# A change to a kernel

A Trainium2 kernel in Tile for eight cores. Each change is traced through the code before it is run; then its result is given, and at the end why.

## The inputs

From the reference program:

~~~python
kernel_name = 'mk_conv_seq_d2_conv_nchw192_914bc8'
~~~

The reference program's inputs, by name, type and shape, before any split over the cores:

~~~text
x: bfloat16 [8, 192, 64, 64]
L0_conv_ln_w: bfloat16 [192]
L0_conv_ln_b: bfloat16 [192]
L0_conv_in_proj_w: bfloat16 [384, 192]
L0_conv_conv_w: bfloat16 [192, 1, 3, 3]
L0_conv_conv_b: bfloat16 [192]
L0_conv_x_proj_w: bfloat16 [4, 20, 192]
L0_conv_dt_proj_w: bfloat16 [4, 192, 12]
L0_conv_dt_proj_b: bfloat16 [4, 192]
L0_conv_A_log: bfloat16 [4, 192, 4]
L0_conv_Ds: bfloat16 [4, 192]
L0_conv_out_norm_w: bfloat16 [192]
L0_conv_out_norm_b: bfloat16 [192]
L0_conv_out_proj_w: bfloat16 [192, 192]
L1_conv_g_w: bfloat16 [96, 192]
L1_conv_g_b: bfloat16 [96]
L1_conv_theta_w: bfloat16 [96, 192]
L1_conv_theta_b: bfloat16 [96]
L1_conv_phi_w: bfloat16 [96, 192]
L1_conv_phi_b: bfloat16 [96]
L1_conv_W_w: bfloat16 [192, 96]
L1_conv_W_b: bfloat16 [192]
~~~

## The kernel

This version passes the check below. Parts that the changes do not touch are left out, as marked.

~~~python
from contextlib import ExitStack
import ml_dtypes
import numpy as np
from concourse import mybir
from concourse.kernels.custom_comms.mesh import tile_mesh_allgather_device
BF = mybir.dt.bfloat16
F32 = mybir.dt.float32
I32 = mybir.dt.int32
AF = mybir.ActivationFunctionType
OP = mybir.AluOpType
AX = mybir.AxisListType
ET = mybir.EngineType
SLOTS = [0, 2, 1, 3]
S_MAX, S_MIN = 1e36, 1e-25
def input_shard_spec():
    return {"x": (("core_a", "core_b", "hbm"), None, None, None)}
def _consts():
    c = {}
    c["ident"] = np.eye(128)
    c["ones"] = np.ones((128, 256)) / 192.0
    rep = np.zeros((128, 4, 128))
    for s in range(4):
# ... lines 23 to 59 left out
def kernel(tc, ins, outs):
# ... lines 61 to 63 left out
    W = {
# ... lines 65 to 70 left out
    P = top.enter_context(tc.sbuf_pool(name="pers", bufs=1))
    PS = top.enter_context(tc.psum_pool(name="psb", bufs=2))
    PB = top.enter_context(tc.psum_pool(name="pbp", bufs=1))
    PSY = top.enter_context(tc.psum_pool(name="psy", bufs=2))
    turn = {"n": 0, "of": 3}
    def big():
        turn["n"] += 1
        return (PB if turn["n"] % turn["of"] == 2 else PS).tile([128, 1024], F32, name="big", tag="big")
    cs_ = _consts()
    call = np.concatenate([cs_[k] for k in cs_], axis=1).astype(bf)
    ctile = P.tile([128, call.shape[1]], BF, name="consts")
    C = {}
# ... lines 83 to 92 left out
    uA = P.tile([128, 4096], BF, name="uA")
    uB = P.tile([128, 2048], BF, name="uB")
    xdbl = P.tile([128, 4096], BF, name="xdbl")
    zdram = nc.dram_tensor("zscratch", [6, 128, 1024], BF)
    wx = P.tile([128, 2, 128], BF, name="wx")
    wth = P.tile([128, 2, 96], BF, name="wth")
    wph = P.tile([128, 2, 96], BF, name="wph")
    wg = P.tile([128, 2, 96], BF, name="wg")
    wwT = P.tile([128, 192], BF, name="wwT")
    wdt = P.tile([128, 6, 4, 32], BF, name="wdt")
    V1 = P.tile([128, 56], F32, name="V1")
    Aneg = P.tile([128, 24], F32, name="Aneg")
    VA = P.tile([128, 2, 8], F32, name="VA")
    VAb = P.tile([128, 2, 8], BF, name="VAb")
    V3 = P.tile([96, 2], F32, name="V3")
    V3b = P.tile([96, 2], BF, name="V3b")
    eps = P.tile([128, 1], F32, name="eps")
    rbias = P.tile([128, 2], F32, name="rbias")
    ibias = P.tile([128, 2], F32, name="ibias")
    zbias = P.tile([128, 6], F32, name="zbias")
    dsum = P.tile([128, 2], F32, name="dsum")
    wow = P.tile([128, 6, 192], BF, name="wow")
    wob = P.tile([128, 6, 192], BF, name="wob")
    dselA = P.tile([128, 128], BF, name="dselA")
    dselB = P.tile([128, 2, 64], BF, name="dselB")
    def full_mm(os_, w, cs, rAs, rB, hs=(0, 1)):
        for o, rA in zip(os_, rAs):
            mm(o, w[:, 0, cs], rA, start=True, stop=False)
        for o, h in zip(os_, hs):
            hr = slice(64 * h, 64 * h + 64)
            mm(o, w[hr, 1, cs], rB[hr, :], start=False, stop=True)
    def halves(p):
        return [p[:, 0:512], p[:, 512:1024]]
    ysball = P.tile([128, 6144], BF, name="ysball")
    ysb = [ysball[:, 1024 * j : 1024 * j + 1024] for j in range(6)]
    xhA = [ysball[:, 2048 + 1024 * i : 3072 + 1024 * i].rearrange("p (h l) -> p h l", h=2) for i in range(4)]
    xhB_ = P.tile([128, 2048], BF, name="xhB")
    xhB = [xhB_[:, 512 * i : 512 * i + 512] for i in range(4)]
    win = P.tile([128, 2, 384], BF, name="win")
    xdram = nc.dram_tensor("xscratch", [2, 4, 4, 4096], BF)
    QB = top.enter_context(tc.sbuf_pool(name="bc", bufs=1))
    Bs = [QB.tile([128, 4096], BF, name=f"B{s}") for s in range(4)]
    Cs = [QB.tile([128, 4096], BF, name=f"C{s}") for s in range(4)]
    QD = top.enter_context(tc.sbuf_pool(name="dt", bufs=2))
# ... lines 137 to 139 left out
    def rowv(t):
        return t.rearrange("p (a h w) -> p h w a", a=2, w=32)
    def colv(t):
        return t.rearrange("p (a h b w) -> p b w a h", a=2, b=2, w=32)
    def order(t, s, c):
        par, q = (c // 4) ^ (s % 2), c % 4
        if s < 2:
            return t[:, 2048 * par + 512 * q : 2048 * par + 512 * q + 512]
        return colv(t)[:, par, 8 * q : 8 * q + 8]
    def xd(s, c):
        return order(xdbl[:], s, c)
    def bc_pe(s, w, c2, copy):
        p = big()
        for e in range(2):
            mm(p[:, 512 * e : 512 * e + 512], selbc[:, 2 * s + w, :], xd(s, 2 * c2 + e), start=True, stop=True)
        copy((Bs, Cs)[w][s][:, 1024 * c2 : 1024 * c2 + 1024], p[:])
    def to_dram(ss):
        for s in ss:
            k = SLOTS[s]
            src = (xdbl if s < 2 else xdV)[32 * k + 12 : 32 * k + 20, :]
            for f in range(2):
                a = f ^ (s % 2)
                nc.sync.dma_start(
                    out=xdram[:, s, :, 2048 * f : 2048 * f + 2048], in_=src[:, 2048 * a : 2048 * a + 2048]
                )
    def bc(s, w, g=None):
        for n in range(4):
            o, i = (Bs, Cs)[w][s][32 * n : 32 * n + 32, :], xdram[w, s, n : n + 1, :].to_broadcast([32, 4096])
            if g is not None:
                o, i = (t.rearrange("p (f l) -> p f l", f=2)[:, :, 1024 * g : 1024 * g + 1024] for t in (o, i))
            nc.sync.dma_start(out=o, in_=i)
    with tc.sbuf_pool(name="pre1", bufs=1) as Q1, tc.sbuf_pool(name="pre", bufs=2) as Q:
# ... lines 172 to 186 left out
        nc.vector.memset(eps[:], 1e-5)
        nc.scalar.dma_start(out=ctile[:, 0:384], in_=nc.inline_tensor(call[:, 0:384].copy(), name="cst")[:, :])
        cst = nc.inline_tensor(call[:, 384:].copy(), name="cst2")
        S2 = Q1.tile([8, 256], BF, name="S2")
        nc.gpsimd.dma_start(out=S2[0:1, 0:192], in_=W["ln_w"].rearrange("(o c) -> o c", o=1))
# ... lines 192 to 203 left out
        cw_r = Q1.tile([128, 2, 9], BF, name="cw_r")
# ... lines 205 to 210 left out
        t_x = Q1.tile([128, 256], BF, name="t_x")
        t_dt = Q1.tile([128, 2, 4, 32], BF, name="t_dt")
        S1 = Q1.tile([56, 128], BF, name="S1")
        AL = Q1.tile([56, 128], BF, name="AL")
        cwf = Q1.tile([128, 2, 9], F32, name="cwf")
        padA = Q1.tile([128, 66, 66], BF, name="padA")
        padB = Q1.tile([128, 34, 66], BF, name="padB")
# ... lines 218 to 249 left out
        def tr(o, i):
            n = i.shape[0]
            nc.tensor.transpose(o, i, ident[0:n, 0:n])
        def small():
            return PSY.tile([128, 512], F32, name="sm", tag="y")
        def put(t, rows, dst, col, dup=nc.vector.tensor_copy, evac=nc.vector.tensor_copy):
            dup(t[0:rows, 192:256], t[0:rows, 128:192])
            pb = small()[:].bitcast(BF)
            tr(pb[:, 0:rows], t[0:rows, 0:128])
            tr(pb[:, 128 : 128 + rows], t[0:rows, 128:256])
            evac(
                dst[:, :, col : col + rows], pb[:, 0:256].rearrange("p (s m) -> p s m", s=2)[:, :, 0:rows]
            )
# ... lines 263 to 265 left out
        def M(i):
            p = big()
            full_mm(halves(p), ones, allm, [xAh[:, h, 512 * i : 512 * i + 512] for h in range(2)], xB[:, 512 * i : 512 * i + 512])
            mub[i] = Q.tile([128, 2, 512], BF, name="mub")
            nc.scalar.copy(mub[i][:].rearrange("p h c -> p (h c)"), p[:])
        def S(i):
            cA[i] = Q.tile([128, 2, 512], BF, name="cA", bufs=3)
            cB[i] = Q.tile([128, 512], BF, name="cB", bufs=3)
            sA[i] = Q.tile([128, 2, 512], BF, name="sA")
            sB[i] = Q.tile([128, 512], BF, name="sB")
            for h in range(2):
                hr = slice(64 * h, 64 * h + 64)
                nc.vector.tensor_tensor(cB[i][hr, :], xB[hr, 512 * i : 512 * i + 512], mub[i][hr, h, :], OP.subtract)
            nc.gpsimd.tensor_tensor(sB[i][:], cB[i][:], cB[i][:], OP.mult)
            nc.vector.tensor_tensor(cA[i][:], xAh[:, :, 512 * i : 512 * i + 512], mub[i][:], OP.subtract)
            nc.vector.tensor_tensor(sA[i][:], cA[i][:], cA[i][:], OP.mult)
        def V(i):
            p = big()
            full_mm(halves(p), ones, allm, [sA[i][:, 0, :], sA[i][:, 1, :]], sB[i])
            lv = Q.tile([128, 1024], F32, name="lv")
            rsd[i] = Q.tile([128, 2, 512], BF, name="rs")
            nc.scalar.activation(lv[:], p[:], AF.Ln, bias=eps[:])
            nc.scalar.activation(rsd[i][:].rearrange("p h c -> p (h c)"), lv[:], AF.Exp, scale=-0.5)
        def H(i):
            nc.vector.tensor_tensor(xhA[i], cA[i][:], rsd[i][:], OP.mult)
            for h in range(2):
                hr = slice(64 * h, 64 * h + 64)
                nc.vector.tensor_tensor(xhB[i][hr, :], cB[i][hr, :], rsd[i][hr, h, :], OP.mult)
# ... lines 294 to 311 left out
        def halo():
            pb = small()
            full_mm([pb[0:64, 0:64]], win, slice(128, 192), [xhA[0][:, 1, 0:64]], xhB[0][:, 0:64], (1,))
            full_mm([pb[64:128, 0:64]], win, slice(128, 192), [xhA[3][:, 0, 448:512]], xhB[3][:, 448:512], (0,))
            nc.vector.tensor_scalar(padB[0:64, 33, 1:65], pb[0:64, 0:64], ibias[0:64, 1:2], None, OP.add)
            nc.vector.tensor_scalar(padB[64:128, 0, 1:65], pb[64:128, 0:64], ibias[64:128, 1:2], None, OP.add)
        def vecs(r):
            nc.vector.tensor_copy(S2[0:r, 192:256], S2[0:r, 128:192])
            pb = small()[:].bitcast(BF)
            tr(pb[:, 0:r], S2[0:r, 0:128])
            tr(pb[:, 8 : 8 + r], S2[0:r, 128:256])
            nc.vector.tensor_copy(VAb[:, :, 0:r], pb[:, 0:16].rearrange("p (a b) -> p a b", a=2)[:, :, 0:r])
            nc.vector.tensor_copy(VA[:, :, 0:r], VAb[:, :, 0:r])
        def w_in(m, eng=nc.vector):
            if m < 2:
                put(t_in[m], 128, winr, 128 * m)
            else:
                put(t_in[m], 128, winr, 128 * m, nc.gpsimd.tensor_copy, nc.scalar.copy)
            ms = slice(128 * m, 128 * m + 128)
            for s in range(2):
                eng.tensor_scalar(win[:, s, ms], winr[:, s, ms], VA[:, s, 0:1], None, OP.mult)
# ... lines 333 to 345 left out
        def w_zrep():
            t = wzrep
            for s in range(2):
                nc.gpsimd.tensor_copy(
                    t[:, s], winr[:, s, 192:384].rearrange("p (j d) -> p j d", j=6).unsqueeze(2).to_broadcast([128, 6, 4, 32])
                )
        def b_z():
            t = wzrep
            p = small()
            for j in range(6):
                mm(p[:, j : j + 1], t[:, 0, j].rearrange("p q d -> p (q d)"), VAb[:, 0, 1:2], start=j == 0, stop=False, skip_group_check=True)
            for j in range(6):
                mm(p[:, j : j + 1], t[0:64, 1, j].rearrange("p q d -> p (q d)"), VAb[0:64, 1, 1:2], start=False, stop=j == 5, skip_group_check=True)
            nc.scalar.copy(zbias[:], p[:, 0:6])
        def taps(a):
            for t9 in range(9):
                nc.gpsimd.tensor_scalar(diag[:, a, t9, :], ident[:], cwf[:, a, t9 : t9 + 1], None, OP.mult)
        def w_x():
            put(t_x, 128, wx, 0, nc.gpsimd.tensor_copy, nc.scalar.copy)
        def w_dt():
            pb = small()[:].bitcast(BF)
            tr(pb[:, 0:128], t_dt[:, 0, :, :].rearrange("p k r -> p (k r)"))
            tr(pb[:, 128:192], t_dt[0:64, 1, :, :].rearrange("p k r -> p (k r)"))
            for s, k in enumerate(SLOTS):
                rs = slice(32 * k, 32 * k + 32)
                nc.scalar.copy(wdt[rs, :, s, :], pb[rs, 0:192].rearrange("p (j d) -> p j d", j=6))
        def w_a():
            nc.gpsimd.tensor_copy(
                S1[32:56, :].rearrange("p (n d) -> p n d", n=4), AL[32:56, :].rearrange("p (d n) -> p n d", n=4)
            )
            pb = small()[:].bitcast(BF)
            tr(pb[:, 0:56], S1[:])
            nc.scalar.copy(V1[:], pb[:, 0:56])
            nc.scalar.activation(Aneg[:], V1[:, 32:56], AF.Exp)
            nc.vector.tensor_scalar(Aneg[:], Aneg[:], -1.0, -1.0e36, OP.mult, OP.max)
        def w_vec():
            pb = small()[:].bitcast(BF)
            tr(pb[0:96, 0:2], S3)
            nc.scalar.copy(V3b[:], pb[0:96, 0:2])
            nc.gpsimd.tensor_copy(V3[:], V3b[:])
            pb = small()[:].bitcast(BF)
            tr(pb[0:96, 0:128], t_w[:, 0, :])
            tr(pb[0:96, 128:192], t_w[0:64, 1, :])
            nc.scalar.copy(wwT[0:96, :], pb[0:96, 0:192])
        def w_q(m):
            put(t_q[m], 96, (wth, wph, wg)[m], 0, nc.gpsimd.tensor_copy, nc.scalar.copy)
        def w_rb():
            for a in range(2):
                p = small()
                if a == 0:
                    mm(p[:, 0:1], wwT[0:96, 0:128], V3b[:, 1:2], start=True, stop=True)
                else:
                    for h in range(2):
                        mm(p[64 * h : 64 * h + 64, 0:1], wwT[0:96, 128:192], V3b[:, 1:2], start=True, stop=True)
                nc.scalar.activation(rbias[:, a : a + 1], p[:, 0:1], AF.Identity, bias=VA[:, a, 3:4])
        def w_d():
            nc.vector.reduce_sum(dsum[:], VA[:, :, 4:8], axis=AX.X)
            nc.gpsimd.tensor_scalar(dselA[:], ident[:], dsum[:, 0:1], None, OP.mult)
            nc.gpsimd.tensor_scalar(dselB[:].rearrange("p h c -> p (h c)"), ident[:], dsum[:, 1:2], None, OP.mult)
        def w_copies():
            for a, rows in ((0, 128), (1, 64)):
                nc.gpsimd.tensor_copy(
                    wo_t[a][0:rows],
                    t_or[0:rows, a, :].rearrange("c (j d) -> c j d", j=6).unsqueeze(2).to_broadcast([rows, 6, 4, 32]),
                )
# ... lines 411 to 424 left out
        def unrow(dst, r0, nr, v, a):
            nc.scalar.activation(
                dst[:].rearrange("p (a h w) -> p a h w", a=2, w=32)[:, :, r0 : r0 + nr, :],
                v.rearrange("p r (w a) -> p a r w", a=2),
                AF.Silu,
                bias=VA[:, a, 2:3],
            )
        def conv(a, c2, es=(0, 1)):
# ... lines 433 to 449 left out
        def conv_ew(eng, a, r0, nr):
            pad = (padA, padB)[a]
            acc = Q1.tile([128, nr, 64], F32, name=f"acc{a}{r0}")
            for t9 in range(9):
                dy, dx = divmod(t9, 3)
                w, v = cwf[:, a, t9 : t9 + 1], pad[:, r0 + dy : r0 + dy + nr, dx : dx + 64]
                if t9 == 0:
                    eng.tensor_scalar(acc[:], v, w, None, OP.mult)
                else:
                    eng.scalar_tensor_tensor(acc[:], v, w, acc[:], OP.mult, OP.add)
            return acc
        def silu_ew(a, r0, nr, acc):
            unrow((uA, uB)[a], r0, nr, acc[:], a)
        def xproj(c2):
# ... lines 464 to 468 left out
            for e in range(2):
                c0 = 1024 * e + 512 * (c2 % 2)
                mm(p[:, 512 * e : 512 * e + 512], wx[hr, 1, :], uB[hr, c0 : c0 + 512], start=False, stop=True)
            nc.scalar.copy(
                xdbl[:].rearrange("p (a l) -> p a l", a=2)[:, :, 512 * c2 : 512 * c2 + 512],
                p[:].rearrange("p (a l) -> p a l", a=2),
            )
        def col_order(c2):
            for b in range(2):
                nc.vector.tensor_copy(
                    xdV[:].rearrange("p (b w a h) -> p b w a h", b=2, a=2, h=32)[:, b, :, :, 8 * c2 : 8 * c2 + 8],
                    colv(xdbl[:])[:, b, :, :, 8 * c2 : 8 * c2 + 8],
                )
# ... lines 482 to 518 left out
        aB = conv_ew(nc.vector, 1, 16, 16)
        aA2 = conv_ew(nc.vector, 0, 56, 8)
        fill += [w_x, w_dt]
        conv(0, 0)
        fill += [lambda: w_in(2, nc.gpsimd), w_vec, lambda: (w_zrep(), w_q(0)), lambda: w_q(1), lambda: w_q(2)]
        fill += [lambda: w_out(0), lambda: w_out(1), w_rb, b_z]
        conv(1, 0)
        conv(0, 1)
        silu_ew(0, 40, 8, aA)
        xproj(0)
        conv(0, 2, (0,))
        silu_ew(1, 16, 16, aB)
        xproj(1)
        for w in range(2):
            for c2 in (0, 2):
                bc_pe(0, w, c2, nc.vector.tensor_copy)
        col_order(0)
        col_order(1)
        conv(0, 3, (0,))
        silu_ew(0, 56, 8, aA2)
        xproj(2)
        xproj(3)
        to_dram((0, 1))
        col_order(2)
        col_order(3)
    with tc.sbuf_pool(name="scan", bufs=2) as Q:
        dts, dtus = {}, {}
        units = []
        for j in range(6):
            for s in range(4):
                for n, g in enumerate((1, 0) if s % 2 else (0, 1)):
                    units.append((j, s, g, n))
        NU = len(units)
        NPE = 4
        zt = {}
        def zgate(j):
            p = big()
            cs = slice(192 + 32 * j, 224 + 32 * j)
            for half in range(2):
                for c in range(2):
                    for q in range(4):
                        i, h = 2 * (q % 2) + c, q // 2
                        o = p[32 * q : 32 * q + 32, 512 * c : 512 * c + 512]
                        hr = slice(64 * h, 64 * h + 64)
                        if half == 0:
                            mm(o, win[:, 0, cs], xhA[i][:, h, :], start=True, stop=False)
                        else:
                            mm(o, win[hr, 1, cs], xhB[i][hr, :], start=False, stop=True)
            z = Q.tile([128, 2048], BF, name="cbd", bufs=1)
            t, zb = z[:, 0:1024], z[:, 1024:2048]
            nc.scalar.activation(zb, p[:], AF.Identity, bias=zbias[:, j : j + 1])
            nc.scalar.activation(t, zb, AF.Tanh, scale=0.5)
            zt[j] = t, zb
        def zmul(j):
            t, zb = zt[j]
            nc.vector.scalar_tensor_tensor(t, t, 1.0, zb, OP.add, OP.mult)
            nc.sync.dma_start(out=zdram[j], in_=t)
        def soft(j, c2):
            if c2 == 0:
                dts[j] = QD.tile([128, 4096], BF, name="dt")
            p = big()
            for e in range(2):
                for s in range(4):
                    o = p[32 * s : 32 * s + 32, 512 * e : 512 * e + 512]
                    mm(o, wdt[:, j, s, :], xd(s, 2 * c2 + e), start=True, stop=True)
            nc.scalar.activation(
                dts[j][:, 1024 * c2 : 1024 * c2 + 1024], p[:], AF.Softplus, bias=V1[:, 12 + j : 13 + j]
            )
        def u_order(j, c2):
            p = big()
            for e in range(2):
                c = 2 * c2 + e
                q = c % 4
                for s in range(4):
                    o = p[32 * s : 32 * s + 32, 512 * e : 512 * e + 512]
                    par = (c // 4) ^ (s % 2)
                    if j < 4:
                        mm(o, ua[:, j, 0:32], order(uA[:], s, c), start=True, stop=True)
                    elif s < 2:
                        c0 = 1024 * par + 512 * (q % 2)
                        mm(o, ub[:, q // 2, j - 4, 0:32], uB[:, c0 : c0 + 512], start=True, stop=True)
                    else:
                        pv = o.rearrange("p (w a h) -> p w a h", a=2, h=32)
                        for hh in range(2):
                            mm(
                                pv[:, :, :, 16 * hh : 16 * hh + 16],
                                ub[:, hh, j - 4, 0:32],
                                colv(uB[:])[:, par, 8 * q : 8 * q + 8],
                                start=hh == 0,
                                stop=hh == 1,
                                skip_group_check=True,
                            )
            return p
        def u4(j, c2):
            if c2 == 0:
                dtus[j] = QD.tile([128, 4096], BF, name="dtu")
            nc.scalar.copy(dtus[j][:, 1024 * c2 : 1024 * c2 + 1024], u_order(j, c2)[:])
        def dtu0(c2, j=0):
            if c2 == 0:
                dtus[j] = QD.tile([128, 4096], BF, name="dtu")
            cs = slice(1024 * c2, 1024 * c2 + 1024)
            nc.vector.tensor_tensor(dtus[j][:, cs], u_order(j, c2)[:], dts[j][:, cs], OP.mult)
        def dtu(j, c2):
            cs = slice(1024 * c2, 1024 * c2 + 1024)
            nc.vector.tensor_tensor(dtus[j][:, cs], dtus[j][:, cs], dts[j][:, cs], OP.mult)
        bt, dr, at, bp, ht, cbd, yps = {}, {}, {}, {}, {}, {}, {}
        def spread(u, t, src):
            j, s, g, n = units[u]
            src = src[32 * s : 32 * s + 32, :].rearrange("p (f l) -> p f l", f=2)[:, :, 1024 * g : 1024 * g + 1024]
            for m in range(4):
                nc.sync.dma_start(out=t[32 * m : 32 * m + 32, :, :], in_=src)
        def load(u):
            bt[u] = Q.tile([128, 2, 1024], BF, name="b", bufs=4)
            spread(u, bt[u], dtus[units[u][0]])
        def loadd(u):
            if NPE <= u < NU:
                dr[u] = Q.tile([128, 2, 1024], BF, name="d", bufs=5)
                spread(u, dr[u], dts[units[u][0]])
        def decay1(u):
            j, s, g, n = units[u]
            col = 6 * SLOTS[s] + j
            if u < NPE:
                dr[u] = Q.tile([128, 2, 1024], BF, name="d", bufs=5)
                for f in (1, 0):
                    p = big()
                    for e in range(2):
                        l0 = 2048 * f + 1024 * g + 512 * e
                        mm(p[:, 512 * e : 512 * e + 512], rep[:, s, :], dts[j][:, l0 : l0 + 512], start=True, stop=True)
                    nc.scalar.activation(dr[u][:, f, :], p[:], AF.Exp, scale=Aneg[:, col : col + 1])
                return
            nc.scalar.activation(dr[u][:], dr[u][:], AF.Exp, scale=Aneg[:, col : col + 1])
        def decay(u):
            j, s, g, n = units[u]
            col = 6 * SLOTS[s] + j
            at[u] = Q.tile([128, 1024], F32, name="a", bufs=3)
            p = big()
            for f in range(2):
                for e in range(2):
                    l0 = 2048 * f + 1024 * g + 512 * e
                    mm(p[:, 512 * e : 512 * e + 512], rep[:, s, :], dts[j][:, l0 : l0 + 512], start=f == 0, stop=f == 1)
            nc.scalar.activation(at[u][:], p[:], AF.Exp, scale=Aneg[:, col : col + 1])
        def half(t, g):
            return t[:].rearrange("p (f l) -> p f l", f=2)[:, :, 1024 * g : 1024 * g + 1024]
        def bmul(u, eng=nc.gpsimd):
            j, s, g, n = units[u]
            eng.tensor_tensor(bt[u][:], bt[u][:], half(Bs[s], g), OP.mult)
        def carry(u):
            nc.vector.tensor_tensor(dr[u][:, 1, :], dr[u][:, 1, :], bt[u][:, 0, :], OP.mult)
        def pairsum(u):
            bp[u] = PB.tile([128, 1024], F32, name="bp", tag="big")
            for r, st_, sp in ((bt[u][:, 1, :], True, False), (dr[u][:, 1, :], False, True)):
                for e in range(2):
                    es = slice(512 * e, 512 * e + 512)
                    mm(bp[u][:, es], ident, r[:, es], start=st_, stop=sp)
        def scan(u):
            j, s, g, n = units[u]
            rev = s % 2 == 1
            ht[u] = Q.tile([128, 1026], BF, name="h", bufs=2)
            st = slice(None, None, -1) if rev else slice(None)
            o, edge = (ht[u][:, 0:1024], ht[u][:, 1024:1025]) if rev else (ht[u][:, 2:1026], ht[u][:, 1:2])
            if n == 0:
                init = 0.0
                nc.vector.memset(edge, 0.0)
            else:
                init = ht[u - 1][:, 0:1] if rev else ht[u - 1][:, 1025:1026]
                nc.vector.tensor_copy(edge, init)
            nc.vector.tensor_tensor_scan(o[:, st], at[u][:, st], bp[u][:, st], init, OP.mult, OP.add)
        def cfold(u, eng):
            j, s, g, n = units[u]
            eng.tensor_tensor(dr[u][:, 0, :], dr[u][:, 0, :], half(Cs[s], g)[:, 0, :], OP.mult)
        def cmul(u):
            j, s, g, n = units[u]
            h0, hp = (0, 1) if s % 2 == 1 else (2, 1)
            nc.vector.tensor_tensor(bt[u][:, 1, :], ht[u][:, h0 : h0 + 1024], half(Cs[s], g)[:, 1, :], OP.mult)
            nc.vector.tensor_tensor(bt[u][:, 0, :], ht[u][:, hp : hp + 1024], dr[u][:, 0, :], OP.mult)
        CB = Q.tile([128, 2048], BF, name="CB", bufs=1)
        cst_ = {}
        def cb_load():
            for w in range(2):
                cst_[w] = (Q.tile([128, 2048], BF, name="cbd", bufs=1) if w else CB)[0:16, :]
                nc.sync.dma_start(out=cst_[w], in_=xdram[w, :, :, 0:2048].rearrange("s n l -> (s n) l"))
        def cb_prod():
            nc.vector.tensor_tensor(cst_[1], cst_[0], cst_[1], OP.mult)
        def cb_make():
            for c2 in range(2):
                p = big()
                for e in range(2):
                    l0 = 1024 * c2 + 512 * e
                    mm(p[:, 512 * e : 512 * e + 512], C["selcb"][0:16, :], cst_[1][:, l0 : l0 + 512], start=True, stop=True)
                nc.scalar.copy(CB[:, 1024 * c2 : 1024 * c2 + 1024], p[:])
        def cb_mul(j):
            cbd[j] = Q.tile([128, 2048], BF, name="cbd", bufs=1)
            nc.vector.tensor_tensor(cbd[j][:], CB[:], dtus[j][:, 0:2048], OP.mult)
        def cb_sum(j, s):
            w = ident[:, 32 * s : 32 * s + 32]
            t = cbd[j][:]
            for c in range(2):
                for q in range(4):
                    o = yps[j][c][32 * q : 32 * q + 32, :]
                    r0 = 16 * q + 8 * c
                    if s < 2:
                        o, r = o.rearrange("p (l a) -> p a l", a=2)[:, s % 2, :], t[:, 32 * r0 : 32 * r0 + 256]
                    else:
                        o = o.rearrange("p (h a w) -> p a h w", a=2, w=64)[:, s % 2]
                        r = t.rearrange("p (w h) -> p h w", h=32)[:, r0 // 2 : r0 // 2 + 4, :]
                    mm(o, w, r, start=False, stop=False, skip_group_check=True)
        def ysum(u):
            j, s, g, n = units[u]
            hc = bt[u]
            if s == 0 and n == 0:
                yps[j] = [PSY.tile([128, 512], F32, name=f"yp{c}", tag="y") for c in range(2)]
                for c in range(2):
                    for q in range(4):
                        r0 = 16 * q + 8 * c
                        if j < 4:
                            w, r = dselA[:, 32 * j : 32 * j + 32], rowv(uA[:])[:, r0 : r0 + 8]
                        else:
                            w = dselB[:, q // 2, 32 * (j - 4) : 32 * (j - 4) + 32]
                            r = rowv(uB[:])[:, r0 % 32 : r0 % 32 + 8]
                        mm(yps[j][c][32 * q : 32 * q + 32, :], w, r, start=True, stop=False, skip_group_check=True)
            yp = yps[j]
            last = s == 3 and n == 1
            hx = hc[:, ::-1, :] if s % 2 else hc[:]
            if s < 2:
                hv = hx.rearrange("p a (h w) -> p h w a", w=32)
                for c in range(2):
                    for qq in range(2):
                        q = 2 * g + qq
                        mm(
                            yp[c][32 * q : 32 * q + 32, :],
                            C["ssum"],
                            hv[:, 16 * qq + 8 * c : 16 * qq + 8 * c + 8],
                            start=False,
                            stop=False,
                            skip_group_check=True,
                        )
            else:
                hv = hx.rearrange("p a (w h) -> p h a w", h=32)
                for c in range(2):
                    for q in range(4):
                        o = yp[c][32 * q : 32 * q + 32, :].rearrange("p (h a w) -> p h a w", a=2, w=64)
                        mm(
                            o[:, :, :, 32 * g : 32 * g + 32],
                            C["ssum"],
                            hv[:, 8 * q + 4 * c : 8 * q + 4 * c + 4],
                            start=False,
                            stop=last,
                            skip_group_check=True,
                        )
            for s2 in ({6: (0, 1, 2, 3)}.get(2 * s + n, ()) if j == 0 else {0: (0, 1), 1: (2, 3)}.get(2 * s + n, ())):
                cb_sum(j, s2)
            if last:
                for c in range(2):
                    o = ysb[j][:, 512 * c : 512 * c + 512]
                    if j == 5 and c == 1:
                        nc.vector.tensor_copy(o, yp[c][:])
                    else:
                        nc.scalar.copy(o, yp[c][:])
        extra, tail = ({u: [] for u in range(-4, NU + 2)} for _ in range(2))
        for j in range(6):
            k = (11, 12, 13, 19, 20, 21)[j]
            tail[k] += [lambda j=j: zgate(j)]
            tail[k + 1] += [lambda j=j: zmul(j)]
        for j in range(1, 6):
            b0 = 8 * (j - 1)
            for i, c2 in enumerate((0, 2, 1, 3)):
                if j == 1:
                    (tail[2] if i < 2 else extra[3]).append(lambda c2=c2: soft(1, c2))
                    extra[(4, 5, 6, 6)[i]] += [lambda c2=c2: dtu0(c2, 1)]
                    continue
                tail[b0 - 2 + i] += [lambda j=j, c2=c2: u4(j, c2)]
                (tail[b0 + 1] if i < 2 else extra[b0 + 2]).append(lambda j=j, c2=c2: soft(j, c2))
                extra[b0 + 3 + i] += [lambda j=j, c2=c2: dtu(j, c2)]
            extra[8 * j] += [lambda j=j: cb_mul(j)]
        tail[5] += [cb_prod]
        extra[6] += [cb_make]
        tail[6] += [lambda: cb_mul(0)]
        for k, f in enumerate((lambda: bc(2, 0), lambda: bc(2, 1), lambda: bc(3, 0), lambda: (bc(3, 1), cb_load()))):
            tail[k] += [f]
        x1A, x1B = Cs[2], uB
        x1Ah = x1A[:].rearrange("p (h l) -> p h l", h=2)
        th = Bs[3][0:97, :].rearrange("p (i h c) -> p i h c", i=4, h=2)
        ph = uA[0:97, :].rearrange("p (i h c) -> p i h c", i=4, h=2)
        gT = xdbl[:, 0 : 32 * 97].rearrange("p (m o) -> p m o", o=97)
        def A1(h, i):
            return x1A[:, 2048 * h + 512 * i : 2048 * h + 512 * i + 512]
        def B1(i):
            return x1B[:, 512 * i : 512 * i + 512]
        yc = [Cs[0][:, 1024 * j : 1024 * j + 1024] for j in range(4)] + [Bs[1][:, 1024 * j : 1024 * j + 1024] for j in range(2)]
        sq = [Bs[1][:, 2048 + 1024 * j : 3072 + 1024 * j] for j in range(2)] + [
            Cs[1][:, 1024 * j : 1024 * j + 1024] for j in range(4)
        ]
        lv = Bs[2][:, 0:2048].bitcast(F32)
        rs_ = Bs[2][:, 2048:3072]
        mub = Bs[2][:, 3072:4096]
        st = {}
        mus, vars_, pas, pbs = {}, {}, {}, {}
        def reload():
            st["xA"], st["xB"] = dts[4], Bs[0][:, 2048:4096]
            st["zs"] = [dtus[4][:, 1024 * j : 1024 * j + 1024] for j in range(4)]
            st["zs"] += [Bs[0][:, 1024 * j : 1024 * j + 1024] for j in range(2)]
            nc.sync.dma_start(out=st["xA"][:], in_=xv[0:128, :])
            for j in range(4):
                nc.sync.dma_start(out=st["zs"][j], in_=zdram[j])
        def reload2():
            for j in (4, 5):
                nc.sync.dma_start(out=st["zs"][j], in_=zdram[j])
            for h in range(2):
                nc.sync.dma_start(out=st["xB"][64 * h : 64 * h + 64, :], in_=xv[128:192, 2048 * h : 2048 * h + 2048])
        def shift(i, part):
            zs = st["zs"]
            c = i % 2
            cs = slice(512 * c, 512 * c + 512)
            hq = [(h, slice(32 * (2 * h + i // 2), 32 * (2 * h + i // 2) + 32)) for h in range(2)]
            xa = st["xA"][:].rearrange("p (h l) -> p h l", h=2)[:, :, 512 * i : 512 * i + 512]
            xb = st["xB"][:, 512 * i : 512 * i + 512]
            p = big()
            for h, qs in hq if part == 0 else ():
                mm(p[:, 512 * h : 512 * h + 512], ident, xa[:, h, :], start=True, stop=False)
            for j in range(6) if part == 0 else ():
                for h, qs in hq:
                    mm(p[:, 512 * h : 512 * h + 512], wob[qs, j, 0:128], zs[j][qs, cs], start=False, stop=j == 5)
            if part == 0:
                nc.scalar.copy(xa, p[:].rearrange("p (h l) -> p h l", h=2))
                return
            for h, qs in hq:
                hs = slice(64 * h, 64 * h + 64)
                mm(p[hs, 512 * h : 512 * h + 512], ident[:, hs], xb, start=True, stop=False)
            for j in range(6):
                for h, qs in hq:
                    hs = slice(64 * h, 64 * h + 64)
                    mm(p[hs, 512 * h : 512 * h + 512], wob[qs, j, 128:192], zs[j][qs, cs], start=False, stop=j == 5)
            for h, qs in hq:
                hs = slice(64 * h, 64 * h + 64)
                nc.scalar.copy(xb[hs, :], p[hs, 512 * h : 512 * h + 512])
        def mean(js):
            if js[0] == 0:
                p = big()
                for c in range(2):
                    mus[c] = p[:, 512 * c : 512 * c + 512]
            for c in range(2):
                for j in js:
                    mm(mus[c], C["blk"], ysb[j][:, 512 * c : 512 * c + 512], start=j == 0, stop=j == 5)
            if js[-1] == 5:
                for c in range(2):
                    nc.scalar.copy(mub[:, 512 * c : 512 * c + 512], mus[c])
        def cut(c):
            return slice(512 * c, 512 * c + 512)
        def center(c, act):
            cs = cut(c)
            for j in range(6):
                nc.vector.tensor_tensor(yc[j][:, cs], ysb[j][:, cs], mub[:, cs], OP.subtract)
                if j in act:
                    nc.scalar.activation(sq[j][:, cs], yc[j][:, cs], AF.Square)
                else:
                    nc.vector.tensor_tensor(sq[j][:, cs], yc[j][:, cs], yc[j][:, cs], OP.mult)
        def gate(c, gp):
            for j in range(6):
                eng = nc.gpsimd if j in gp else nc.vector
                eng.tensor_tensor(ysb[j][:, cut(c)], yc[j][:, cut(c)], st["zs"][j][:, cut(c)], OP.mult)
        def var(c):
            cs = cut(c)
            v = PSY.tile([128, 512], F32, name="var", tag="y")
            for j in range(6):
                mm(v[:], C["blk"], sq[j][:, cs], start=j == 0, stop=j == 5)
            nc.scalar.activation(lv[:, cs], v[:], AF.Ln, bias=eps[:])
            nc.scalar.activation(rs_[:, cs], lv[:, cs], AF.Exp, scale=-0.5)
        def scale(c):
            for j in JO:
                nc.vector.tensor_tensor(ysb[j][:, cut(c)], ysb[j][:, cut(c)], rs_[:, cut(c)], OP.mult)
        def tiles(c):
            for i in (c, c + 2):
                for h in range(2):
                    q = 2 * h + i // 2
                    yield i, h, slice(32 * q, 32 * q + 32)
        def startA(c):
            for i in (c, c + 2):
                pas[i] = big()
                for h in range(2):
                    xa = st["xA"][:, 2048 * h + 512 * i : 2048 * h + 512 * i + 512]
                    mm(pas[i][:, 512 * h : 512 * h + 512], ident, xa, start=True, stop=False)
        def startB(c):
            p = big()
            for n, i in enumerate((c, c + 2)):
                pbs[i] = p[:, 512 * n : 512 * n + 512]
                for h in range(2):
                    hs = slice(64 * h, 64 * h + 64)
                    xb = st["xB"][:, 512 * i : 512 * i + 512]
                    mm(pbs[i][hs, :], ident[:, hs], xb, start=True, stop=False, skip_group_check=True)
        def projA(c, w, src, stop):
            for j in JO:
                for i, h, qs in tiles(c):
                    o = pas[i][:, 512 * h : 512 * h + 512]
                    mm(o, w[qs, j, 0:128], src[j][qs, cut(c)], start=False, stop=stop and j == 2)
        def projB(c, w, src, stop):
            for j in JO:
                for i, h, qs in tiles(c):
                    o = pbs[i][64 * h : 64 * h + 64, :]
                    mm(o, w[qs, j, 128:192], src[j][qs, cut(c)], start=False, stop=stop and j == 2, skip_group_check=True)
        JO = (3, 4, 5, 0, 1, 2)
        def residA(c):
            for n, i in enumerate((c, c + 2)):
                o, p = x1Ah[:, :, 512 * i : 512 * i + 512], pas[i][:].rearrange("p (h l) -> p h l", h=2)
                if n == 0:
                    nc.scalar.copy(o, p)
                else:
                    nc.vector.tensor_copy(o, p)
        def residB(c):
            nc.vector.tensor_copy(B1(c), pbs[c])
            nc.scalar.copy(B1(c + 2), pbs[c + 2])
        def heads(i):
            p, p2 = big(), big()
            a = [A1(0, i), A1(1, i)]
            for w, pp in ((wth, p), (wph, p2)):
                for h in range(2):
                    mm(pp[0:96, 512 * h : 512 * h + 512], w[:, 0, :], a[h], start=True, stop=False)
            for w, pp in ((wth, p), (wph, p2)):
                for h in range(2):
                    hr = slice(64 * h, 64 * h + 64)
                    mm(pp[0:96, 512 * h : 512 * h + 512], w[hr, 1, :], B1(i)[hr, :], start=False, stop=True)
            nc.vector.tensor_scalar(th[0:96, i, :, :].rearrange("p h c -> p (h c)"), p[0:96, :], V3[:, 0:1], None, OP.add)
            nc.scalar.copy(ph[0:96, i, :, :].rearrange("p h c -> p (h c)"), p2[0:96, :])
            g = [PSY.tile([128, 512], F32, name="g", tag="y") for h in range(2)]
            for part in range(2):
                for m in range(4):
                    ms = slice(128 * m, 128 * m + 128)
                    for h in range(2):
                        hr = slice(64 * h, 64 * h + 64)
                        o = g[h][:, 96 * m : 96 * m + 96]
                        if part == 0:
                            mm(o, a[h][:, ms], wg[:, 0, :], start=m == 0, stop=False, skip_group_check=True)
                        else:
                            mm(o, B1(i)[hr, ms], wg[hr, 1, :], start=False, stop=m == 3, skip_group_check=True)
            for h in range(2):
                t0 = 8 * i + 4 * h
                o, p = gT[:, t0 : t0 + 4, 0:96], g[h][:, 0:384].rearrange("p (m o) -> p m o", m=4)
                if h:
                    nc.scalar.copy(o, p)
                else:
                    nc.vector.tensor_copy(o, p)
        extra[38] += [reload]
        extra[40] += [reload2, lambda: nc.gpsimd.memset(gT[:, :, 96:97], 1.0)]
        tail[45] += [lambda: nc.scalar.preload_act_table_set("natural_log_exp_and_others")]
        for k, a in enumerate(((1, 0), (1, 1), (3, 0), (3, 1))):
            tail[42 + k] += [lambda a=a: shift(*a)]
        dv, ac = nc.vector.tensor_copy, nc.scalar.copy
        nc.scalar.preload_act_table_set("softplus")
        bc(0, 0, 1)
        to_dram((2, 3))
        soft(0, 0)
        soft(0, 2)
        dtu0(0)
        dtu0(2)
        load(0)
        bc(1, 0)
        soft(0, 1)
        soft(0, 3)
        nc.scalar.preload_act_table_set("exp_and_others")
        decay1(0)
        dtu0(1)
        dtu0(3)
        load(1)
        bc(0, 1, 1)
        load(2)
        bc(1, 1)
        bmul(0, nc.vector)
        turn["of"] = 99999
        turn["n"] = 3
        carry(0)
        decay(0)
        pairsum(0)
        cfold(0, nc.vector)
        decay1(1)
        decay(1)
        bmul(1, nc.vector)
        bmul(2)
        decay1(2)
        while fill:
            fill.pop(0)()
        for u in range(NU):
            if u >= 1:
                ysum(u - 1)
            for f in extra[u]:
                f()
            loadd(u + 4)
            if u + 3 < NU:
                load(u + 3)
            if 1 < u + 2 < NU and u:
                bmul(u + 2)
            if u + 1 < NU:
                gp = u % 5 in (1, 3) and u > 4
                if gp:
                    cfold(u + 1, nc.gpsimd)
                carry(u + 1)
            scan(u)
            if u + 1 < NU:
                pairsum(u + 1)
            if u + 3 < NU:
                decay1(u + 3)
            if u + 2 < NU:
                decay(u + 2)
            for f in tail[u]:
                f()
            cmul(u)
            if u + 1 < NU and not gp:
                cfold(u + 1, nc.vector)
            if u == 46:
                mean(range(5))
        ysum(NU - 1)
        turn["of"] = 3
        turn["n"] = 0
        mean([5])
        startA(0)
        projA(0, wob, st["zs"], False)
        center(0, range(6))
        var(0)
        center(1, (3, 4, 5))
        gate(0, (0, 1, 2))
        startB(0)
        projB(0, wob, st["zs"], False)
        scale(0)
        gate(1, (0, 1, 2))
        projA(0, wow, ysb, True)
        residA(0)
        var(1)
        scale(1)
        projB(0, wow, ysb, True)
        residB(0)
        startA(1)
        startB(1)
        projA(1, wow, ysb, True)
        residA(1)
        projB(1, wow, ysb, True)
        residB(1)
        for i in (0, 2, 1, 3):
            heads(i)
    top_manual.close()
    with tc.sbuf_pool(name="att2", bufs=2) as Q, tc.sbuf_pool(name="att3", bufs=1) as Q1:
        thf, phf = Bs[3][0:97, :], uA[0:97, :]
        sums = Q1.tile([128, 32], F32, name="sums")
        smm = Q1.tile([128, 2], F32, name="smm")
        everys = {}
        def key(n):
            return 8 * (0, 2, 1, 3)[n // 8] + n % 8
        CH = [(256 * c, (0, 1)) for c in range(6)] + [(256 * c, (h,)) for c in (6, 7) for h in range(2)]
        def scores(c, b, kk):
            c0, hs = CH[c]
            w = 256 * len(hs)
            nk = 1024 // w
            p = big()
            for e in range(nk):
                m = key(b * nk + e)
                mm(
                    p[:, w * e : w * e + w],
                    phf[0:kk, 128 * m : 128 * m + 128],
                    th[0:kk, c0 // 512, hs[0] : hs[-1] + 1, c0 % 512 : c0 % 512 + 256],
                    start=True,
                    stop=True,
                )
            e_ = Q.tile([128, 1024], BF, name="e", bufs=4)
            nc.scalar.activation(e_[:], p[:], AF.Exp)
            return e_
        def values(yq, c, b, e_):
            ns = 2 * len(CH[c][1])
            nk, w = 8 // ns, 128 * ns
            for e in range(nk):
                n = b * nk + e
                for s in range(ns):
                    mm(
                        yq[:, 128 * s : 128 * s + 97],
                        e_[:, w * e + 128 * s : w * e + 128 * s + 128],
                        gT[:, key(n), :],
                        start=n == 0 and s == 0,
                        stop=n == 31,
                        skip_group_check=True,
                    )
        def norm(c, yq):
            c0, hs = CH[c]
            ns = 2 * len(hs)
            yv = yq[:].rearrange("p (s o) -> p s o", s=4)[:, 0:ns, :]
            sm = sums[:, c0 // 64 + 2 * hs[0] :][:, 0:ns]
            nc.vector.tensor_copy(sm.unsqueeze(2), yv[:, :, 96:97])
            rc = Q.tile([128, 4], F32, name="rc")
            nc.vector.reciprocal(rc[:, 0:ns], sm)
            yn = Q.tile([128, 4, 96], BF, name="yn")
            nc.vector.tensor_tensor(
                yn[:, 0:ns, :], yv[:, :, 0:96], rc[:, 0:ns].unsqueeze(2).to_broadcast([128, ns, 96]), OP.mult
            )
            return yn
        def flip(c, yq, yn):
            ns = 2 * len(CH[c][1])
            yb = yq[:].bitcast(BF)
            for s in range(ns):
                nc.tensor.transpose(yb[0:96, 128 * s : 128 * s + 128], yn[:, s, :], ident[:])
            yt = Q.tile([96, 512], BF, name="yt")
            nc.vector.tensor_copy(yt[:, 0 : 128 * ns], yb[0:96, 0 : 128 * ns])
            return yt
        def outA(c, o, yt, mine):
            c0, hs = CH[c]
            w = 256 * len(hs)
            mm(o[:, 0:w], wwT[0:96, 0:128], yt[:, 0:w], start=True, stop=True)
            nc.vector.scalar_tensor_tensor(
                mine[:, 0:w].rearrange("p (h l) -> p h l", l=256),
                o[:, 0:w].rearrange("p (h l) -> p h l", l=256),
                rbias[:, 0:1],
                x1Ah[:, hs[0] : hs[-1] + 1, c0 : c0 + 256],
                OP.add,
                OP.add,
            )
        def outB(c, o, yt, mine):
            c0, hs = CH[c]
            w = 256 * len(hs)
            for n, h in enumerate(hs):
                mm(o[64 * h : 64 * h + 64, 0:256], wwT[0:96, 128:192], yt[:, 256 * n : 256 * n + 256], start=True, stop=True)
            rs = slice(64 * hs[0], 64 * hs[-1] + 64)
            nc.vector.scalar_tensor_tensor(
                mine[rs, w : w + 256], o[rs, 0:256], rbias[rs, 1:2], x1B[rs, c0 : c0 + 256], OP.add, OP.add
            )
            if len(hs) == 1:
                nc.gpsimd.memset(mine[64 - 64 * hs[0] : 128 - 64 * hs[0], w : w + 256], 0.0)
        def send(c, mine, flagged):
# ... lines 1140 to 1148 left out
            every = Q.tile([128, 8, w + 2], BF, name=f"every{w}")
# ... lines 1150 to 1161 left out
        def attend(kk, check):
            LAG = 2
# ... lines 1164 to 1166 left out
            with tc.manual_schedule(engines={ET.PE, ET.Activation}):
                for t in range(len(steps) + LAG + 16):
# ... lines 1169 to 1173 left out
                    if 0 <= v < len(steps):
                        c, b = steps[v]
                        if b == 0:
                            yqs[c] = PSY.tile([128, 512], F32, name="yq", tag="y")
                        values(yqs[c], c, b, es.pop(v))
                        if b == 8 * len(CH[c][1]) - 1:
                            late = c >= len(CH) - 2
                            def s1(c=c):
                                st[c] = {"yn": norm(c, yqs[c]), "mine": Q.tile([128, 770], BF, name="mine")}
                            def s2(c=c):
                                st[c]["yt"] = flip(c, yqs[c], st[c]["yn"])
                            def s3(c=c, late=late):
                                st[c]["o"] = big() if late else None
                                outA(c, st[c]["o"][:, 0:512] if late else yqs[c][:], st[c]["yt"], st[c]["mine"])
                            def s4(c=c, late=late):
                                outB(c, st[c]["o"][:, 512:1024] if late else yqs[c][:], st[c]["yt"], st[c]["mine"])
                                send(c, st[c]["mine"], check and c == len(CH) - 1)
                            for d, f in ((1, s1), (2, s2), (3, s3), (4, s4)):
                                todo.setdefault(t + d, []).append(f)
        attend(96, True)
        fl = Q1.tile([128, 2], BF, name="fl")
        fint = Q1.tile([1, 1], I32, name="fint")
# ... lines 1196 to 1201 left out
        with tc.If(bad > 0):
            nc.gpsimd.memset(ph[96:97, :, :, :], 1.0)
            mx = Q1.tile([128, 32, 4], F32, name="mx")
# ... lines 1205 to 1216 left out
            nm = Q1.tile([128, 32], BF, name="nm")
            mxr = Q1.tile([128, 32], F32, name="mxr")
# ... lines 1219 to 1223 left out
            nmT = Q1.tile([32, 128], BF, name="nmT")
# ... lines 1225 to 1229 left out
~~~

## The check

Each version is built for the chip and then run in the instruction-level simulator with its race detector on. The run must end, and the outputs must be finite and agree with the reference within bounds. A version can fail by a data race, a semaphore race, a deadlock, NaN or inf, wrong values, a read of memory that it has not written, or a refusal by the build. The simulator fills memory that was never written with NaN and refuses most reads of bytes that still belong to an earlier tile. Tile gives a tile its slot at its first write; tiles of one tag take their slots in the order in which the code first writes them, while other ready work may be reordered; a deadlock over slots is found when the kernel is built. The race detector takes semaphore waits and drains, with what follows from them, as order. Queue order serves between TensorE's matmuls and transposes, except in the row-tile case below; on another engine it does not order a compute instruction's write after an earlier compute instruction's read, whatever the distance. It also counts as data races, when nothing orders them, two engines on one PSUM bank and 32-partition quadrant, reads included; two matmuls from different row tiles of one tiling mode into one bank and quadrant; and two Pool instructions in which different Q7 cores both read or both write the same 16 partitions, the cores being counted from each operand's start partition. A wait on an engine's compute instruction covers its earlier compute instructions. Most reads of SBUF or PSUM bytes last written under another tensor's name are refused, padding included.

## Change 1, to the kernel above

~~~diff
--- before.py
+++ after.py
@@ -609,10 +609,10 @@
                                 skip_group_check=True,
                             )
             return p
-        def u4(j, c2):
+        def u4(j, c2, copy=nc.scalar.copy):
             if c2 == 0:
                 dtus[j] = QD.tile([128, 4096], BF, name="dtu")
-            nc.scalar.copy(dtus[j][:, 1024 * c2 : 1024 * c2 + 1024], u_order(j, c2)[:])
+            copy(dtus[j][:, 1024 * c2 : 1024 * c2 + 1024], u_order(j, c2)[:])
         def dtu0(c2, j=0):
             if c2 == 0:
                 dtus[j] = QD.tile([128, 4096], BF, name="dtu")
@@ -765,7 +765,7 @@
                             stop=last,
                             skip_group_check=True,
                         )
-            for s2 in ({6: (0, 1, 2, 3)}.get(2 * s + n, ()) if j == 0 else {0: (0, 1), 1: (2, 3)}.get(2 * s + n, ())):
+            for s2 in ({7: (0, 1, 2, 3)}.get(2 * s + n, ()) if j == 0 else {0: (0, 1), 1: (2, 3)}.get(2 * s + n, ())):
                 cb_sum(j, s2)
             if last:
                 for c in range(2):
@@ -784,15 +784,15 @@
             for i, c2 in enumerate((0, 2, 1, 3)):
                 if j == 1:
                     (tail[2] if i < 2 else extra[3]).append(lambda c2=c2: soft(1, c2))
-                    extra[(4, 5, 6, 6)[i]] += [lambda c2=c2: dtu0(c2, 1)]
+                    extra[(4, 5, 6, 6)[i]] += [lambda c2=c2: dtu(1, c2)]
                     continue
                 tail[b0 - 2 + i] += [lambda j=j, c2=c2: u4(j, c2)]
                 (tail[b0 + 1] if i < 2 else extra[b0 + 2]).append(lambda j=j, c2=c2: soft(j, c2))
                 extra[b0 + 3 + i] += [lambda j=j, c2=c2: dtu(j, c2)]
             extra[8 * j] += [lambda j=j: cb_mul(j)]
-        tail[5] += [cb_prod]
-        extra[6] += [cb_make]
-        tail[6] += [lambda: cb_mul(0)]
+        tail[6] += [cb_prod]
+        extra[7] += [cb_make]
+        tail[7] += [lambda: cb_mul(0)]
         for k, f in enumerate((lambda: bc(2, 0), lambda: bc(2, 1), lambda: bc(3, 0), lambda: (bc(3, 1), cb_load()))):
             tail[k] += [f]
         x1A, x1B = Cs[2], uB
@@ -977,6 +977,8 @@
         decay1(0)
         dtu0(1)
         dtu0(3)
+        u4(1, 0, dv)
+        u4(1, 2, dv)
         load(1)
         bc(0, 1, 1)
         load(2)
@@ -990,7 +992,9 @@
         cfold(0, nc.vector)
         decay1(1)
         decay(1)
+        u4(1, 1, dv)
         bmul(1, nc.vector)
+        u4(1, 3, dv)
         bmul(2)
         decay1(2)
         while fill:
@@ -1011,12 +1015,14 @@
                     cfold(u + 1, nc.gpsimd)
                 carry(u + 1)
             scan(u)
-            if u + 1 < NU:
+            if u < 2:
                 pairsum(u + 1)
             if u + 3 < NU:
                 decay1(u + 3)
             if u + 2 < NU:
                 decay(u + 2)
+            if 2 <= u < NU - 1:
+                pairsum(u + 1)
             for f in tail[u]:
                 f()
             cmul(u)
~~~

### Trace

1. The diff, hunk by hunk.
 - `u4` gains `copy=nc.scalar.copy`; it allocates `dtus[j]` (pool QD, tag `dtu`, bufs=2) and takes one `big()` PSUM tile per call.
 - `ysum`: for j == 0, `cb_sum` moves from 2s+n == 6 (unit 6) to 7 (unit 7); it touches `yps[0]` and reads `cbd[0]`.
 - `extra[4,5,6,6]`: `dtu0(c2, 1)` becomes `dtu(1, c2)`, SBUF only.
 - `cb_prod` moves tail[5] to tail[6], `cb_make` extra[6] to extra[7], `cb_mul(0)` tail[6] to tail[7]; these touch `CB`, tag `cbd` (bufs=1) and `dtus[0]`.
 - Prologue: `u4(1, 0..3, dv)` is added, writing `dtus[1]` from the Vector engine.
 - Loop: for u >= 2, `pairsum(u + 1)` moves behind `decay1(u + 3)` and `decay(u + 2)`.

2. `u4` and the prologue calls. `dtu0(0)` first-writes `dtus[0]`; `u4(1, 0, dv)` then first-writes `dtus[1]`, so the two `dtu` slots are both taken. For j=1, `u_order` uses `ua[:, j, 0:32]` and `order(uA[:], s, c)`, both already used by `dtu0`. The output is a [128,1024] fp32 PSUM tile copied to bf16 SBUF by Vector, which is legal. The four calls cover columns 0-1023, 2048-3071, 1024-2047 and 3072-4095, the whole tile. The last two follow `turn["of"] = 99999`, `turn["n"] = 3`, so they draw from PS (bufs=2) and do not meet `bp[0]` in PB. Their PS slots wait for the Act Exp of `decay(1)` and the like, which do not wait for these copies. This closes.

3. `dtu(1, c2)`: is `dtus[1]` complete before `load` reads it? soft(1,0) and soft(1,2) are in tail[2]; soft(1,1) and soft(1,3) in extra[3]. `dtu(1,0)` is in extra[4], (1,2) in extra[5], (1,1) and (1,3) in extra[6]. `load(8)` runs at u=5, unit (1,0,g=0), and reads columns of c2 = 0 and 2, after extra[5]. `load(9)` at u=6 reads g=1, after extra[6]. The in-place multiply has each c2 block written by `u4` first, under the same name. Correct.

4. `cb_sum` at unit 7. Unit 7 is j=0, s=3, n=1, so `last` is true and its matmuls carry `stop=last`. Then `cb_sum(0, 0..3)` issues `start=False, stop=False`. Does a late accumulation survive? The Trainium skill's PSUM page says the last flag has no observable effect, bits remain set, and a matmul without the first flag adds; `skip_group_check=True` is on these. The evacuation follows `cb_sum` in `ysum`. `ysum(7)` is called at the start of u=8, before extra[8]'s `cb_mul(1)` reallocates `cbd`. `cb_mul(0)` in tail[7] precedes it. The values are complete.

5. The shifted cb chain, on tags. `cst_[1]` (tag `cbd`) is loaded in tail[3], multiplied in tail[6], and read by `cb_make` in extra[7]; `cbd[0]` takes the slot in tail[7]. `zgate` takes `cbd` from tail[11] on. The `cbd` order is kept. `CB` is read as `cst_[0]` by `cb_prod` before `cb_make` writes it.

6. The same chain, on `dtus[0]`. `cb_mul(0)` reads `dtus[j][:, 0:2048]` with j=0. Who takes `dtus[0]`'s slot next? For j=2, b0 = 8, and `tail[b0 - 2 + i] += u4(j, c2)` puts `u4(2, 0)` in tail[6]. That call does `dtus[2] = QD.tile(...)` with bufs=2, the third tile of the tag, so its first write waits for the release of `dtus[0]`, which depends on all accessors of that tile. `load(7)` at u=4 is the last spread; the last accessor is `cb_mul(0)`.

7. How did that work before? In tail[6], `u4(2, 0)` was appended first and `cb_mul(0)` after it, so the Act copy of `u4(2, 0)` already waited for a Vector instruction later in the text. That instruction needed `CB`, which `cb_make` wrote by `nc.scalar.copy` in extra[6], ahead of `u4(2, 0)` on Act. Vector could reach `cb_mul(0)`, so there was no cycle.

8. Now: `u4(2, 0)` keeps its place in tail[6] and its default `nc.scalar.copy`. `cb_make` with its two `nc.scalar.copy(CB[...])` is in extra[7], one trip later. The chain is: Act copy of `u4(2, 0)` waits for the release of `dtus[0]`; that waits for `cb_mul(0)` on Vector (tail[7]); that reads `CB`, written by Act copies of `cb_make`; those stand behind the copy of `u4(2, 0)` in the Act order of the text. With Act held to program order, the cycle closes for certain.

9. Is Act held to program order here? If not, the scheduler could issue the `cb_make` copies ahead of the blocked one: `u4(2, 0)` would hold one PS slot and the other would serve `cb_make`. The opening of `top_manual` is in left-out lines; `top_manual.close()` ends it after the loop. `attend` uses `tc.manual_schedule(engines={ET.PE, ET.Activation})`. The placed `preload_act_table_set` calls and the hand-made interleaving point to Act being manual in the loop too, but no printed line states the set.

10. `pairsum` after `decay`. `bp[u + 1]` in PB (bufs=1) waits for `scan(u)`, issued earlier in the trip. `decay(u + 2)` takes a PS slot and `at`, bufs=3: `at[u + 2]` replaces `at[u - 1]`, read by `scan(u - 1)`. Trips u=0 and 1 keep the old place, and `2 <= u < NU - 1` covers units up to 47 (u=46). Every unit has one `pairsum` before its `scan`. No cycle and no lost wait.

11. Weighing. The prologue, the `dtu` change, the late `cb_sum` and the `pairsum` move hold. The fault is the slot of `dtus[0]`: its last reader now depends on Act work written after the Act instruction that needs the slot. Under a manual Act order the builder should report a deadlock over slots. The one way out is a freely scheduled Act, which the unseen opening of `top_manual` could allow. The forecast is a deadlock at build.

Verdict before the run: it deadlocks (chance of passing: 17 in 100).

### Result

The version deadlocked.

~~~text
concourse.bass_interp.DeadlockException: Deadlock detected!
Tile dtu_1259 (needed by I-1269, InstTensorCopy from kernel.py::615) is waiting for a slot of tag 'dtu' (without tag= or offset=, a tile's tag is its name) of pool 'dt' (bufs=2); all of that tag's slots are held by dtu_719, dtu_799.
Tile big_1285 (needed by I-1286, InstMatmult from kernel.py::707) is waiting for a slot of tag 'big' (without tag= or offset=, a tile's tag is its name) of pool 'psb' (bufs=2); all of that tag's slots are held by big_1260, big_1281.
Tile d_1376 (needed by I-1377, InstDMACopy from kernel.py::629) is waiting for a slot of tag 'd' (without tag= or offset=, a tile's tag is its name) of pool 'scan' (bufs=5); all of that tag's slots are held by d_1106, d_1149, d_1189, d_1230, d_1289.
If the tiles on a line above must be live at the same time, raise bufs= for their tag or give some of them another tag.
Core 0, ins I-1284, InstTensorCopy from kernel.py::708 deadlocked waiting for instruction I-1269, InstTensorCopy from kernel.py::615 to start in instruction I-1284
Core 0, ins I-1287, InstMatmult from kernel.py::707 deadlocked waiting for instruction I-1286, InstMatmult from kernel.py::707 to start in instruction I-1287
Core 0, ins I-1288, InstTensorCopy from kernel.py::708 deadlocked waiting for instruction I-1286, InstMatmult from kernel.py::707 to complete in instruction I-1288
Core 0, ins I-1288, InstTensorCopy from kernel.py::708 deadlocked waiting for instruction I-1287, InstMatmult from kernel.py::707 to complete in instruction I-1288
Core 0, ins I-1288, InstTensorCopy from kernel.py::708 deadlocked waiting for instruction I-1284, InstTensorCopy from kernel.py::708 to start in instruction I-1288
Core 0, ins I-1304, InstActivation from kernel.py::649 deadlocked waiting for instruction I-1288, InstTensorCopy from kernel.py::708 to start in instruction I-1304
[cut]
~~~

## Trying a fix

Steps 6 to 8 found this cycle. `dtu_1259` is `dtus[2]`, first written by I-1269 (line 615, the copy of `u4(2, 0)`); `dtu_719` and `dtu_799` hold both slots. I-1284 (line 708, `cb_make`) waits for I-1269 to start. `u4(2, 0)` must follow `cb_make`.

~~~diff
--- before.py
+++ after.py
@@ -787,5 +787,5 @@
                     extra[(4, 5, 6, 6)[i]] += [lambda c2=c2: dtu(1, c2)]
                     continue
-                tail[b0 - 2 + i] += [lambda j=j, c2=c2: u4(j, c2)]
+                tail[b0 - 2 + i + (j == 2)] += [lambda j=j, c2=c2: u4(j, c2)]
                 (tail[b0 + 1] if i < 2 else extra[b0 + 2]).append(lambda j=j, c2=c2: soft(j, c2))
                 extra[b0 + 3 + i] += [lambda j=j, c2=c2: dtu(j, c2)]
~~~

The four `u4(2, c2)` calls move to `tail[7]` to `tail[10]`. The copies of `cb_make` in `extra[7]` now precede the Act instruction that needs the slot, and `cb_mul(0)` in `tail[7]` can release `dtus[0]`, as in the passing order one trip earlier. The first `dtu(2, c2)` is in `extra[11]`, so every block is still written in time. The risks are the two `big` slots beside the moved `pairsum`, and `cb_sum` after `stop=last`. Chance of passing: 84 in 100.

The patched version passed the check.

The run confirms that the one-line shift clears the cycle and that the late `cb_sum` after `stop=last` and the moved `pairsum` pass beside it; the patched version was not run on a chip. The patch cures the fault. It gives up one trip of lead between `u4(2, c2)` and `dtu(2, c2)`. Moving the cb chain back one trip would also remove this cycle, at the price of that hunk; that version was not run.

## Why change 1 failed

Tile gives a tile its slot at its first write, and a slot comes free only after every accessor of the tile that holds it; with `bufs=2` the third `dtu` tile needs that release. Before the change `cb_make` stood in `extra[6]`, ahead of `u4(2, 0)` in `tail[6]` on Activation, so the last reader, `cb_mul(0)`, could finish while the copy waited.

On a chip. The build stops while the instructions are being ordered, so no program exists and nothing reaches a chip.

The trace in hindsight. Steps 6 to 8 decided it, and they hold: the third `dtu` tile, its last blocker `cb_mul(0)`, and `cb_make` one trip behind `u4(2, 0)` on Activation.

Step 9 rested on left-out lines, the opening of `top_manual`, and left one way out, a freely ordered Activation engine. The result settles that doubt for these copies: I-1284 waits for I-1269 to start. The failing build tested no values, so step 4 was open until the patched version passed with `cb_sum` still behind the `stop=last` matmuls. The changes of steps 2, 3 and 10 also stand in the patched version.

To carry over. When a change delays the last reader of a tile in a full tag, find the next tile's first write and check that nothing the delayed reader needs stands behind that write on an engine held to program order.
